# A change to a kernel

A Trainium2 kernel in raw Bass. Each change is traced through the code before it is run; then its result is given, and at the end why.

## The inputs

The reference program's inputs, by name, type and shape:

~~~text
x: float32 [10000, 512]
src: int32 [5000]
dst: int32 [5000]
edge_attr_64: float32 [5000, 64]
L0_gnn_W_e: float32 [64, 512]
L0_gnn_b_e: float32 [512]
L0_gnn_W1: float32 [512, 1024]
L0_gnn_b1: float32 [1024]
L0_gnn_g1: float32 [1024]
L0_gnn_beta1: float32 [1024]
L0_gnn_W2: float32 [1024, 512]
L0_gnn_b2: float32 [512]
L0_gnn_g2: float32 [512]
L0_gnn_beta2: float32 [512]
L0_gnn_eps: float32 []
L0_ffn_controller: float32 [512, 16, 4]
L0_ffn_f1: float32 [512, 16, 4, 32]
L0_ffn_f2: float32 [16, 4, 32, 512]
~~~

## The kernel

This version passes the check below. Parts that the changes do not touch are left out, as marked.

~~~python
import numpy as np
import concourse.bass as bass
from concourse import mybir
from contextlib import ExitStack
F32 = mybir.dt.float32
F32R = mybir.dt.float32r
I32 = mybir.dt.int32
ALU = mybir.AluOpType
ACT = mybir.ActivationFunctionType
AX = mybir.AxisListType
N, H = 10000, 512
E, ED = 5000, 64
P = 128
KH = H // P
# ... lines 15 to 26 stand in the diff
RT = CW // SUB
GT = 16
NE, NS, FF = 16, 4, 32
ES = NE * NS
GB = P // GT
TB = 8
BW = TB * P
NB = -(-N // BW)
F2P = 4
QB = ES // GT
UB = 3
def wait_apart(eng, met, *waits):
    found = [(sem, value if isinstance(value, int) else eng.to_reg(value)) for sem, value in waits]
# ... lines 40 to 335 stand in the diff
    dve.wait_ge(hi_done, k + 1)
    nc_v.tensor_tensor(lo[:, k, :], whole[:, k, :], hi[:, k, :].bitcast(F32), ALU.subtract).then_inc(lo_done, 1)
def product(nc, out, w_hi, w_lo, a_hi, a_lo, chunks, m, ready=None):
    cols = slice(m * P, (m + 1) * P)
    for k in range(chunks):
        if ready:
            ready(k)
        nc.tensor.matmul(out, w_hi[:, k, cols], a_hi[:, k, :], start=(k == 0), stop=False)
        nc.tensor.matmul(out, w_hi[:, k, cols], a_lo[:, k, :], start=False, stop=False)
        last = nc.tensor.matmul(out, w_lo[:, k, cols], a_hi[:, k, :], start=False, stop=(k == chunks - 1))
    return last
def gnn_up(nc, sem, psum, ident, mhalf, x, agg, w1, vec, h1T, stats1, W2, w2):
    with ExitStack() as ctx:
        def sb(name, shape, dt=F32):
            return ctx.enter_context(nc.sbuf_tensor(name, shape, dt))
        whi, wlo = w1["hi"], w1["lo"]
        b1c, epsc, ope = vec["b1"], vec["eps"], sb("one_plus_eps", [P, 1])
        xt = [sb(f"xt{i}", [P, SUB, H]) for i in range(2)]
        at = [sb(f"at{i}", [P, SUB, H]) for i in range(2)]
        ht = sb("ht", [P, SUB, H])
        st = sb("st", [P, SUB, 6])
        mv = sb("mv", [P, SUB, 2])
        ve, rs, rse = sb("ve", [P, SUB]), sb("rs", [P, SUB]), sb("rse", [P, SUB])
        hhi = [sb(f"hhi{i}", [P, KH, CW], F32R) for i in range(2)]
        hlo = [sb(f"hlo{i}", [P, KH, CW], F32R) for i in range(2)]
        h1o = [sb(f"h1o{i}", [P, KF, CW]) for i in range(2)]
        tb, mb = psum[0:KH], psum[4:8]
        w2ld, w2h, w2l = sem("w2_loaded"), sem("w2_hi_done"), sem("w2_lo_done")
# ... lines 364 to 367 left out
        bst, bag, vpe, rst, rsd = sem("xstats"), sem("xmeanvar"), sem("xvar_eps"), sem("xrstd"), sem("xrstd_eps")
        opr = sem("ope_ready")
        nrm, hrd = sem("x_normalized"), sem("h_ready")
        tpr, hir, lor = sem("h_transposed"), sem("h_hi_ready"), sem("h_lo_ready")
        mmr, evr, str_ = sem("h1_psum"), sem("h1_evicted"), sem("h1_stats")
        def span(c):
            return bass.ds(c * CW, CW)
        def chunks(eng, body):
            body(1, 1)
            body(2, 0)
            with eng.Fori(1, (NCH - 2) // 2) as it:
# ... lines 379 to 381 left out
        def static(c, least):
            return isinstance(c, int) and c < least
        with nc.Block() as block:
            @block.sync
            def _(sp):
                def load(c, b):
                    if not static(c, 2):
                        sp.wait_ge(hrd, (c - 1) * SUB)
                    for table, to, done in ((x, xt, ldx), (agg, at, lda)):
                        rows = table[span(c), :].rearrange("(j p) h -> p j h", p=RT)
                        for p0, p1 in ((0, RT // 16 * 16), (RT // 16 * 16, RT)):
                            sp.dma_start(to[b][p0:p1, :, :], rows[p0:p1]).then_inc(done[b], 16)
                def store(c, b):
                    sp.wait_ge(evr, (c + 1) * KF)
                    sp.dma_start(h1T[:, :, span(c)].rearrange("m p n -> p m n"), h1o[b][:, :, :]).then_inc(sto[b], 16)
                load(0, 0)
                load(1, 1)
                sp.dma_start(w2["whole"][:, :, :], W2.rearrange("(k p) n -> p k n", p=P)).then_inc(w2ld, 16)
                load(2, 0)
                store(0, 0)
                with sp.Fori(0, (NCH - 4) // 2) as it:
                    load(it * 2 + 3, 1)
                    store(it * 2 + 1, 1)
                    load(it * 2 + 4, 0)
                    store(it * 2 + 2, 0)
                load(NCH - 1, 1)
                store(NCH - 3, 1)
                store(NCH - 2, 0)
                for m in range(0, KF, 2):
                    sp.wait_ge(evr, (NCH - 1) * KF + m + 2)
                    sp.dma_start(h1T[m:m + 2, :, span(NCH - 1)].rearrange("m p n -> p m n"), h1o[1][:, m:m + 2, :])\
# ... lines 413 to 417 left out
            def _(pool):
                def root(c, b):
                    pool.wait_ge(vpe, c + 1)
                    nc.gpsimd.tensor_tensor(rs[0:RT, :], ve[0:RT, :], mhalf[0:RT, 0:SUB], ALU.pow).then_inc(rst, 1)
                root(0, 0)
                def body(c, b):
                    root(c, b)
                    if isinstance(c, int) and c <= 2:
                        half = range((c - 1) * KF // 2, c * KF // 2)
                        pool.wait_ge(w2ld, 16)
                        for k in half:
                            nc.gpsimd.tensor_copy(w2["hi"][:, k, :], w2["whole"][:, k, :]).then_inc(w2h, 1)
                        for k in half:
                            pool.wait_ge(w2h, k + 1)
                            nc.gpsimd.tensor_tensor(w2["lo"][:, k, :], w2["whole"][:, k, :],
                                                    w2["hi"][:, k, :].bitcast(F32), ALU.subtract).then_inc(w2l, 1)
# ... lines 434 to 436 left out
            def _(dve):
                nc.vector.tensor_scalar_add(ope[:, :], epsc[:, :], 1.0).then_inc(opr, 1)
                dve.wait_ge(opr, 1)
                def prepare(c, b):
                    dve.wait_ge(ldx[b], (c - b) * 16 + 32)
                    for j in range(SUB):
                        nc.vector.bn_stats(st[0:RT, j, :], xt[b][0:RT, j, :]).then_inc(bst, 1)
                    for j in range(SUB):
                        wait_apart(dve, (opr, 1), (bst, c * SUB + j + 1))
                        nc.vector.bn_aggr(mv[0:RT, j, :], st[0:RT, j, :]).then_inc(bag, 1)
                    dve.wait_ge(bag, c * SUB + SUB)
                    nc.vector.tensor_scalar_add(ve[0:RT, :], mv[0:RT, :, 1], EPS).then_inc(vpe, 1)
                    dve.wait_ge(rst, c + 1)
                    nc.vector.tensor_scalar(rse[0:RT, :], rs[0:RT, :], ope[0:RT, 0:1], None, ALU.mult).then_inc(rsd, 1)
                    dve.wait_ge(rsd, c + 1)
                    if not static(c, 1):
                        dve.wait_ge(tpr, c * KH)
                    for j in range(SUB):
                        nc.vector.tensor_scalar(ht[0:RT, j, :], xt[b][0:RT, j, :], mv[0:RT, j, 0:1], rse[0:RT, j:j + 1],
                                                ALU.subtract, ALU.mult).then_inc(nrm, 1)
                    dve.wait_ge(lda[b], (c - b) * 16 + 32)
                    for j in range(SUB):
                        dve.wait_ge(nrm, c * SUB + j + 1)
                        nc.vector.tensor_tensor(ht[0:RT, j, :], ht[0:RT, j, :], at[b][0:RT, j, :], ALU.add).then_inc(hrd, 1)
                def low(c, b):
                    if not static(c, 2):
                        dve.wait_ge(mmr, (c - 1) * KF)
                    for k in range(KH):
                        dve.wait_ge(hir, c * KH + k + 1)
                        nc.vector.tensor_tensor(hlo[b][:, k, :], tb[k][:, 0:CW], hhi[b][:, k, :].bitcast(F32),
                                                ALU.subtract).then_inc(lor, 1)
                def stats(c, b, m0, m1):
                    for m in range(m0, m1):
                        dve.wait_ge(evr, c * KF + m + 1)
                        nc.vector.bn_stats(stats1[:, m, bass.ds(c * 6, 6)], h1o[b][:, m, :]).then_inc(str_, 1)
# ... lines 472 to 482 left out
            def _(act):
                def high(c, b):
                    if not static(c, 2):
                        act.wait_ge(mmr, (c - 1) * KF)
                    for k in range(KH):
                        act.wait_ge(tpr, c * KH + k + 1)
                        nc.scalar.activation(hhi[b][:, k, :], tb[k][:, 0:CW], ACT.Copy).then_inc(hir, 1)
                def evict(c, b, m0, m1):
# ... lines 491 to 496 left out
                    for m in range(m0, m1):
                        act.wait_ge(mmr, c * KF + m + 1)
                        nc.scalar.activation(h1o[b][:, m, :], mb[m % 4][:, 0:CW], ACT.Identity,
                                             bias=b1c[:, m:m + 1]).then_inc(evr, 1)
# ... lines 501 to 508 left out
            def _(pe):
                def turn(c, b):
                    if static(c, 1):
                        for j in range(SUB):
                            pe.wait_ge(hrd, j + 1)
                            for k in range(KH):
                                last = nc.tensor.transpose(tb[k][:, j * RT:(j + 1) * RT],
                                                           ht[0:RT, j, k * P:(k + 1) * P], ident[0:RT, 0:RT])
                                if j == SUB - 1:
                                    last.then_inc(tpr, 1)
                        return
                    pe.wait_ge(hrd, (c + 1) * SUB)
                    pe.wait_ge(lor, c * KH)
                    for k in range(KH):
                        for j in range(SUB):
                            last = nc.tensor.transpose(tb[k][:, j * RT:(j + 1) * RT], ht[0:RT, j, k * P:(k + 1) * P],
                                                       ident[0:RT, 0:RT])
                        last.then_inc(tpr, 1)
# ... lines 527 to 541 left out
    agr, vpe, rst, scr, tmr, shr = sems
# ... lines 543 to 552 left out
def gnn_down(nc, sem, psum, mhalf, h1T, vec, w2, h2T, stats1, stats2):
    with ExitStack() as ctx:
        def sb(name, shape, dt=F32):
            return ctx.enter_context(nc.sbuf_tensor(name, shape, dt))
        whi, wlo = w2["hi"], w2["lo"]
        b2c, gc, bc = vec["b2"], vec["g1"], vec["beta1"]
        mv, ve, rs = sb("mv1", [P, KF, 2]), sb("ve1", [P, KF]), sb("rs1", [P, KF])
        sc, sh = sb("scale1", [P, KF]), sb("shift1", [P, KF])
        h1 = [sb(f"h1in{i}", [P, KF, CW]) for i in range(2)]
        aw = sb("a_whole", [P, KF, CW])
# ... lines 563 to 588 left out
                def load(c, b):
                    if not static(c, 2):
                        sp.wait_ge(hir, (c - 1) * KF)
                    sp.dma_start(h1[b][:, :, :], h1T[:, :, span(c)].rearrange("m p n -> p m n")).then_inc(ldh[b], 16)
# ... lines 593 to 684 left out
def mixture(nc, sem, psum, ident, mhalf, x, h2T, x1d, vec, controller, f1, f2, out, stats2):
    with ExitStack() as ctx:
        def sb(name, shape, dt=F32):
            return ctx.enter_context(nc.sbuf_tensor(name, shape, dt))
# ... lines 689 to 701 left out
        st, mv = sb("st2", [P, 6]), sb("mvx", [P, 2])
        ve, rs = sb("vex", [P, 1]), sb("rsx", [P, 1])
        xn = sb("xn2", [P, H])
# ... lines 705 to 732 left out
        bst, bag, vpe, rst = sem("x1_stats"), sem("x1_meanvar"), sem("x1_var_eps"), sem("x1_rstd")
        xnr, xhr, xlr, t2, xTr = sem("xn2_ready"), sem("xn2_hi_r"), sem("xn2_lo_r"), sem("xn2_transposed"), sem("xn2T_ready")
# ... lines 735 to 758 left out
        def exists(k, j):
            return k is not None and not (isinstance(k, int) and k == NB - 1 and j >= TB)
# ... lines 761 to 814 left out
        with nc.Block() as block:
# ... lines 816 to 942 left out
                def normalize(k, j):
                    t = k * TB + j
                    dve.wait_ge(rst, t + 1)
                    if not static(t, 1):
                        dve.wait_ge(t2, t)
                        dve.wait_ge(xlr, t)
                    nc.vector.tensor_scalar(xn[:, :], x1[j % 2][:, :], mv[:, 0:1], rs[:, 0:1],
                                            ALU.subtract, ALU.mult).then_inc(xnr, 1)
# ... lines 951 to 1072 left out
            def _(pe):
                def turn_g(k, kb, j, rowed):
# ... lines 1075 to 1080 left out
                    for c in range(KH):
                        last = nc.tensor.transpose(bA[:, c * P:(c + 1) * P],
                                                   gT[:, c, (j % 2) * P:(j % 2 + 1) * P], ident[:, :])
                    last.then_inc(t1, 1)
                def turn_x(k, j):
# ... lines 1086 to 1089 left out
                    for c in range(KH):
                        last = nc.tensor.transpose(bB[:, c * P:(c + 1) * P], xn[:, c * P:(c + 1) * P], ident[:, :])
                    last.then_inc(t2, 1)
                def logits(k, j):
# ... lines 1094 to 1100 left out
                    for c in range(KH):
                        last = nc.tensor.matmul(bL, cts[:, c, :], xT[:, c, :], start=(c == 0), stop=(c == KH - 1))
                    last.then_inc(lgp, 1)
                def turn_p(k, j):
# ... lines 1105 to 1107 left out
                    nc.tensor.transpose(bP, pn[j % 2][:, :].bitcast(F32), ident[0:ES, 0:ES]).then_inc(ptp, 1)
# ... lines 1109 to 1124 left out
                def rows(k, kb, j, turned):
                    if k is not None:
                        pe.wait_ge(x1r, k * TB + turned)
                    if not static(kb * TB + j, 1):
                        pe.wait_ge(rr, kb * TB + j)
                    pe.wait_ge(pTr, kb * TB + j + 1)
                    for b in range(QB):
                        last = nc.tensor.matmul(bA[:, b * P:(b + 1) * P], rep[:, b * P:(b + 1) * P], pT[:, j, :],
                                                start=True, stop=True)
                    last.then_inc(rp, 1)
                def inter(kb, u):
# ... lines 1136 to 1143 left out
                    for i in range(NS):
                        e = 4 * b + i
                        last = nc.tensor.matmul(bI[u % UB][32 * i:32 * i + 32, :],
                                                ibd[:, e, j, :, :].rearrange("p s g -> p (s g)"), f2s[:, e, :],
                                                start=True, stop=True)
                    last.then_inc(ip, 1)
# ... lines 1150 to 1159 left out
                def inner(k, h):
# ... lines 1161 to 1164 left out
                    for e in range(8 * h, 8 * h + 8):
                        for c in range(KH):
                            for s in range(NS):
                                es = e * NS + s
                                last = nc.tensor.matmul(
# ... lines 1170 to 1172 left out
                    last.then_inc(inp, 1)
                def body(k, kb):
                    turned, rowed = (0 if static(k, 1) else 2), 0
                    for what, n in schedule(k, kb):
# ... lines 1177 to 1189 left out
                        if what == "rows":
                            rows(k, kb, n, turned)
# ... lines 1192 to 1202 left out
def gnn_mixture(nc, x, src, dst, edge_attr, W_e, b_e, W1, b1, g1, beta1, W2, b2, g2, beta2, eps,
                controller, f1, f2, out):
    agg = nc.dram_tensor("aggregate", [N + TRASH, H], F32, kind="Internal").ap()
    h1T = nc.dram_tensor("h1T", [KF, P, N], F32, kind="Internal").ap()
    h2T = nc.dram_tensor("h2T", [KH, P, N], F32, kind="Internal").ap()
    x1d = nc.dram_tensor("x1", [NB * BW, H], F32, kind="Internal").ap()
    with ExitStack() as ctx:
        psum = [ctx.enter_context(nc.psum_tensor(f"bank{i}", [P, 512], F32)) for i in range(8)]
        ident = ctx.enter_context(nc.sbuf_tensor("ident", [P, P], F32))
        mhalf = ctx.enter_context(nc.sbuf_tensor("mhalf", [P, KF], F32))
        stats2 = ctx.enter_context(nc.sbuf_tensor("stats2", [P, KH, NCH * 6], F32))
        def sem(name):
            return ctx.enter_context(nc.semaphore(name))
        vectors = {"b1": b1, "g1": g1, "beta1": beta1, "b2": b2, "g2": g2, "beta2": beta2, "eps": eps}
        vec = {name: ctx.enter_context(nc.sbuf_tensor(f"{name}_by_channel", [P, max(v.shape[0] // P, 1)], F32))
               for name, v in vectors.items()}
        identity = sem("identity_ready")
        with nc.Block() as block:
            @block.gpsimd
            def _(pool):
                nc.gpsimd.memset(ident[:, :], 0.0).then_inc(identity, 1)
                pool.wait_ge(identity, 1)
                nc.gpsimd.affine_select(out=ident[:, :], in_=ident[:, :], compare_op=ALU.not_equal, fill=1.0,
                                        base=0, pattern=[[-1, P]], channel_multiplier=1).then_inc(identity, 1)
                pool.wait_ge(identity, 2)
                nc.gpsimd.memset(mhalf[:, :], -0.5).then_inc(identity, 1)
                pool.wait_ge(identity, 3)
            @block.tensor
            def _(pe):
                pe.wait_ge(identity, 3)
        with nc.sbuf_tensor("stats1", [P, KF, NCH * 6], F32) as stats1, ExitStack() as second:
            def split_buffers(ctx, name, chunks, width):
                return {part: ctx.enter_context(nc.sbuf_tensor(f"{name}_{part}", [P, chunks, width], F32R))
                        for part in ("hi", "lo")}
            w2 = split_buffers(second, "w2", KF, H)
            with ExitStack() as first:
                w1 = split_buffers(first, "w1", KH, F)
# ... lines 1240 to 1246 stand in the diff
_INS = ["x", "src", "dst", "edge_attr_64", "L0_gnn_W_e", "L0_gnn_b_e", "L0_gnn_W1", "L0_gnn_b1", "L0_gnn_g1",
        "L0_gnn_beta1", "L0_gnn_W2", "L0_gnn_b2", "L0_gnn_g2", "L0_gnn_beta2", "L0_gnn_eps", "L0_ffn_controller",
        "L0_ffn_f1", "L0_ffn_f2"]
def kernel(**inputs):
    import concourse.bacc as _bacc
    from concourse.bass_utils import run_bass_kernel_spmd as _run
    nc = _bacc.Bacc("TRN2", target_bir_lowering=False, num_devices=1)
    arrays, args = {}, []
    for name in _INS:
        a = np.ascontiguousarray(inputs[name])
        if a.ndim == 0:
            a = a.reshape(1)
        arrays[f"in_{name}"] = a
        args.append(nc.dram_tensor(f"in_{name}", a.shape, mybir.dt.from_np(a.dtype), kind="ExternalInput").ap())
    args.append(nc.dram_tensor("out_0", (N, H), F32, kind="ExternalOutput").ap())
    gnn_mixture(nc, *args)
    r = _run(nc, [arrays], core_ids=[0])
    return r.results[0]["out_0"]
~~~

## The check

Each version is built for the chip and then run in the instruction-level simulator with its race detector on. The run must end, and the outputs must be finite and agree with the reference within bounds. A version can fail by a data race, a semaphore race, a deadlock, NaN or inf, wrong values, a read of memory that it has not written, or a refusal by the build. The simulator fills memory that was never written with NaN and refuses most reads of bytes that still belong to an earlier tile. The race detector takes semaphore waits and drains, with what follows from them, as order. Queue order serves between TensorE's matmuls and transposes, except in the row-tile case below; on another engine it does not order a compute instruction's write after an earlier compute instruction's read, whatever the distance. It also counts as data races, when nothing orders them, two engines on one PSUM bank and 32-partition quadrant, reads included; two matmuls from different row tiles of one tiling mode into one bank and quadrant; and two Pool instructions in which different Q7 cores both read or both write the same 16 partitions, the cores being counted from each operand's start partition. A wait on an engine's compute instruction covers its earlier compute instructions. Most reads of SBUF or PSUM bytes last written under another tensor's name are refused, padding included.

## Change 1, to the kernel above

~~~diff
--- before.py
+++ after.py
@@ -15,12 +15,13 @@
 F = 2 * H
 KF = F // P
 EPS = 1e-5
-PAIRS = -(-E // (2 * P))
-ER = E - (PAIRS * 2 - 1) * P
-PU = 4
-ROOTS = 3
+EP, ET = 125, 40
+EW = 4
+EN = ET // EW
+XW, EARLY = 3, 2
 ZQ = 3
-TRASH = 2 * P
+ZC = 2048
+TRASH = EW * P
 CW = 500
 NCH = N // CW
 SUB = 4
@@ -40,296 +41,274 @@
     eng.wait_ge(*met)
     for sem, value in found:
         eng.wait_ge(sem, value)
-def edge_aggregate(nc, sem, psum, ident, x, src, dst, edge_attr, W_e, b_e, agg, W1, w1, vectors, vec):
+def edge_aggregate(nc, sem, psum, ident, x, src, dst, edge_attr, W_e, b_e, agg, W1, w1, vectors, vec, w2):
     with ExitStack() as ctx:
         def sb(name, shape, dt=F32):
             return ctx.enter_context(nc.sbuf_tensor(name, shape, dt))
-        def buffers(name, shape, dt=F32, n=PU):
-            return [sb(f"{name}{i}", shape, dt) for i in range(n)]
-        zeros = sb("zeros", [P, 2048])
+        zeros = sb("zeros", [P, ZC])
         web = sb("web", [ED + 1, H])
-        before = sb("before", [P, 2, 2 * P])
-        trash = sb("trash", [P, 2])
-        mhalf = sb("mhalf_e", [P, 2])
-        eaT = sb("eaT", [ED + 1, PU, 2 * P])
-        dcol, scol = buffers("dcol", [P, 2], I32, PU + 1), buffers("scol", [P, 2], I32, PU + 1)
-        drow, ea = buffers("drow", [P, 2 * P], I32, PU + 1), buffers("ea", [P, 2, ED], F32, PU + 1)
-        xg = buffers("xg", [P, 2, H])
-        dcolf, cnt, away = buffers("dcolf", [P, 2]), buffers("cnt", [P, 2]), buffers("away", [P, 2])
-        sel, scr = buffers("sel", [P, 2, 2 * P]), sb("scr", [P, 2, 2 * P])
-        idx = buffers("idx", [P, 2], I32)
-        st, mv = buffers("est", [P, 2, 6]), buffers("emv", [P, 2, 2])
-        ve, rs, nb = buffers("eve", [P, 2]), buffers("ers", [P, 2]), buffers("enb", [P, 2])
-        xn, pre = buffers("exn", [P, 2, H]), buffers("pre", [P, 2, H])
-        msg, comb = buffers("msg", [P, 2, H]), buffers("comb", [P, 2, H])
-        tp, emb, cps = psum[0:2], psum[2:6], psum[6:8]
+        before = sb("before", [P, EW * EP])
+        trash, mhalf = sb("trash", [P, EW]), sb("mhalf_e", [P, EW])
+        scol, dcol = sb("scol", [EP, ET], I32), sb("dcol", [EP, ET], I32)
+        drow = sb("drow", [P, E], I32)
+        ea = sb("ea", [EP, ET, ED])
+        drowf = [sb(f"drowf{i}", [P, EW * EP]) for i in range(2)]
+        dcolf, cnt = sb("dcolf", [P, ET]), sb("cnt", [P, ET])
+        away, gone = sb("away", [P, ET]), sb("gone", [P, ET])
+        idx = sb("idx", [EP, ET], I32)
+        eaT = sb("eaT", [ED + 1, 2, EW * EP])
+        xg = sb("xg", [P, XW * EW, H])
+        st, mv = sb("est", [P, ET, 6]), sb("emv", [P, ET, 2])
+        ve, rs, nb = sb("eve", [P, ET]), sb("ers", [P, ET]), sb("enb", [P, ET])
+        sel = [[sb(f"sel{i}_{j}", [P, (j + 1) * EP], F32R) for j in range(EW)] for i in range(3)]
+        scr = [sb(f"scr{j}", [P, (j + 1) * EP]) for j in range(EW)]
+        comb = sb("comb", [EP, 2 * EW, H])
+        mhi, mlo = w2["hi"], w2["lo"]
+        tp, emb, cps = psum[0:2], psum[2:5], psum[5:8]
         wld, const = sem("edge_w_loaded"), sem("edge_const")
         zeroed = [sem(f"zeroed{i}") for i in range(ZQ)]
-        vld = sem("vectors_loaded")
-        w1ld, w1h, w1l = sem("w1_loaded"), sem("w1_hi_done"), sem("w1_lo_done")
-        ld = [sem(f"edge_loaded{i}") for i in range(PU + 1)]
-        gat = [sem(f"rows_gathered{i}") for i in range(PU)]
+        vld, w1ld, w1h, w1l = sem("vectors_loaded"), sem("w1_loaded"), sem("w1_hi_done"), sem("w1_lo_done")
+        lds, ldd, ldr, lde = sem("src_loaded"), sem("dst_loaded"), sem("dst_row_loaded"), sem("attr_loaded")
+        gat = [sem(f"rows_gathered{i}") for i in range(XW)]
         sca = sem("rows_added")
-        dcf, sl, ct, aw, ix = sem("dstf"), sem("sel_ready"), sem("cnt_ready"), sem("away_ready"), sem("idx_ready")
+        zr, dcf, drf, sl, ct = sem("zeros_ready"), sem("dstf"), sem("dst_row_f"), sem("sel_ready"), sem("cnt_ready")
+        aw, gn, ix = sem("away_ready"), sem("gone_ready"), sem("idx_ready")
         bst, bag, vpe, rst, nbr = sem("estats"), sem("emeanvar"), sem("evar_eps"), sem("erstd"), sem("emean_rstd")
-        xnr, prr, msr = sem("exn_ready"), sem("pre_ready"), sem("msg_ready")
+        prr, msr, mhr, mlr = sem("pre_ready"), sem("msg_ready"), sem("msg_hi_ready"), sem("msg_lo_ready")
         tpr, etr, emr, cpr, cbr = sem("ea_transposed"), sem("eaT_ready"), sem("emb_ready"), sem("comb_psum"), sem("comb_ready")
-        CONST = 10
-        LOADS = 7 * 16
+        CONST = 6
         flat = agg.rearrange("a b -> (a b)").rearrange("(p c) -> p c", p=P)
         cols = flat.shape[1]
-        pieces = [(c, min(c + 2048, cols)) for c in range(0, cols, 2048)]
-        TURNS = PAIRS // PU
-        def pair_of(it, u):
-            it, u = it + u // PU, u % PU
-            return it * PU + u, u, it
-        def inputs(g, u):
-            return PU if isinstance(g, int) and g == PAIRS - 1 else u
-        def loaded(g, u, it):
-            return (ld[PU], LOADS) if inputs(g, u) == PU else (ld[u], (it + 1) * LOADS)
-        def turns(eng, turn):
-            turn(0)
-            with eng.Fori(1, TURNS - 2) as it:
-                turn(it)
-            turn(TURNS - 2)
-            turn(TURNS - 1)
-        def exists(it, u):
-            return not isinstance(it, int) or it * PU + u < PAIRS
-        def from_(g, least):
-            return not isinstance(g, int) or g >= least
-        def all_zero(eng):
-            for i in range(ZQ):
-                eng.wait_ge(zeroed[i], 16 * len(pieces[i::ZQ]))
-        def load(eng, it, u):
-            g, u, it = pair_of(it, u)
-            i, e0 = inputs(g, u), g * 2 * P
-            if i == u and from_(g, PU):
-                wait_apart(eng, (const, CONST), (ix, 2 * (g - PU + 1)), (gat[u], it * 32), (tpr, g - PU + 1))
-            rows = (P, P) if i == u else (P, ER)
-            for j, p in enumerate(rows):
-                span = bass.ds(e0 + j * P, p)
-                eng.dma_start(scol[i][0:p, j:j + 1], src[span].rearrange("(p a) -> p a", a=1)).then_inc(ld[i], 16)
-                eng.dma_start(dcol[i][0:p, j:j + 1], dst[span].rearrange("(p a) -> p a", a=1)).then_inc(ld[i], 16)
-                eng.dma_start(ea[i][0:p, j, :], edge_attr[span, :]).then_inc(ld[i], 16)
-            eng.dma_start(drow[i][:, 0:sum(rows)], dst[bass.ds(e0, sum(rows))].rearrange("(a p) -> a p", a=1)
-                          .to_broadcast([P, sum(rows)])).then_inc(ld[i], 16)
+        pieces = [(c, min(c + ZC, cols)) for c in range(0, cols, ZC)]
+        def window(w):
+            return range(w * EW, (w + 1) * EW)
+        def slot(t):
+            return t % (XW * EW)
         with nc.Block() as block:
             @block.sync
             def _(sp):
+                sp.dma_start(scol[:, :], src.rearrange("(p i) -> p i", i=ET)).then_inc(lds, 16)
+                sp.dma_start(dcol[:, :], dst.rearrange("(p i) -> p i", i=ET)).then_inc(ldd, 16)
+                sp.dma_start(drow[:, :], dst.rearrange("(a e) -> a e", a=1).to_broadcast([P, E])).then_inc(ldr, 16)
+                attr = edge_attr.rearrange("(p i) d -> p i d", i=ET)
+                for p0, p1 in ((0, EP // 16 * 16), (EP // 16 * 16, EP)):
+                    sp.dma_start(ea[p0:p1, :, :], attr[p0:p1]).then_inc(lde, 16)
                 sp.dma_start(web[0:ED, :], W_e).then_inc(wld, 16)
                 sp.dma_start(web[ED:ED + 1, :], b_e.rearrange("(a n) -> a n", a=1)).then_inc(wld, 16)
-                sp.wait_ge(const, 1)
+                sp.wait_ge(zr, 1)
                 for i, (c0, c1) in enumerate(pieces):
                     if i >= ZQ:
                         sp.wait_ge(zeroed[i % ZQ], 16 * (i // ZQ))
                     sp.dma_start(flat[:, c0:c1], zeros[:, 0:c1 - c0]).then_inc(zeroed[i % ZQ], 16)
-                sp.wait_ge(const, CONST)
-                load(sp, TURNS - 1, PU - 1)
-                def turn(it):
-                    for u in range(PU):
-                        if exists(it, u + PU + 1):
-                            load(sp, it, u + PU)
-                    if isinstance(it, int) and it == 0:
-                        sp.dma_start(w1["whole"][:, :, :], W1.rearrange("(k p) n -> p k n", p=P)).then_inc(w1ld, 16)
-                        with nc.allow_non_contiguous_dma(reason="vectors by channel"):
-                            for name in ("b1", "g1", "beta1", "b2", "g2", "beta2"):
-                                sp.dma_start(vec[name][:, :], vectors[name].rearrange("(m p) -> p m", p=P)).then_inc(vld, 16)
-                        sp.dma_start(vec["eps"][:, :], vectors["eps"].rearrange("(a n) -> a n", a=1).to_broadcast([P, 1]))\
-                            .then_inc(vld, 16)
-                turns(sp, turn)
+                for i in range(ZQ):
+                    sp.wait_ge(zeroed[i], 16 * len(pieces[i::ZQ]))
+                sp.dma_start(w1["whole"][:, :, :], W1.rearrange("(k p) n -> p k n", p=P)).then_inc(w1ld, 16)
+                with nc.allow_non_contiguous_dma(reason="vectors by channel"):
+                    for name in ("b1", "g1", "beta1", "b2", "g2", "beta2"):
+                        sp.dma_start(vec[name][:, :], vectors[name].rearrange("(m p) -> p m", p=P)).then_inc(vld, 16)
+                sp.dma_start(vec["eps"][:, :], vectors["eps"].rearrange("(a n) -> a n", a=1).to_broadcast([P, 1]))\
+                    .then_inc(vld, 16)
                 sp.wait_ge(vld, 16 * len(vec))
-                sp.wait_ge(sca, 32 * PAIRS)
-                all_zero(sp)
+                sp.wait_ge(sca, 16 * ET)
             @block.scalar
             def _(act):
-                def attributes(it, u):
-                    g, u, it = pair_of(it, u)
-                    act.wait_ge(tpr, g + 1)
-                    if from_(g, PU):
-                        act.wait_ge(emr, 2 * (g - PU + 1))
-                    nc.scalar.activation(eaT[0:ED, u, :], tp[u % 2][0:ED, 0:2 * P], ACT.Copy).then_inc(etr, 1)
-                def normalize(it, u):
-                    g, u, it = pair_of(it, u)
-                    act.wait_ge(nbr, g + 1)
-                    if from_(g, PU):
-                        act.wait_ge(prr, 2 * (g - PU + 1))
-                    for j in range(2):
-                        nc.scalar.activation(xn[u][:, j, :], xg[u][:, j, :], ACT.Identity, bias=nb[u][:, j:j + 1],
-                                             scale=rs[u][:, j:j + 1]).then_inc(xnr, 1)
-                def turn(it):
-                    for u in range(PU):
-                        g, _, _ = pair_of(it, u)
-                        if exists(it, u + 1):
-                            attributes(it, u + 1)
-                        for j in range(2):
-                            act.wait_ge(prr, 2 * g + j + 1)
-                            if from_(g, PU) and j == 0:
-                                act.wait_ge(cpr, 2 * (g - PU + 1))
-                            nc.scalar.activation(msg[u][:, j, :], pre[u][:, j, :], ACT.Relu).then_inc(msr, 1)
-                        if exists(it, u + 1):
-                            normalize(it, u + 1)
-                        for j in range(2):
-                            act.wait_ge(cpr, 2 * g + j + 1)
-                            if from_(g, PU) and j == 0:
-                                act.wait_ge(sca, (g - PU + 1) * 32)
-                            nc.scalar.activation(comb[u][:, j, :], cps[j][:, :], ACT.Copy).then_inc(cbr, 1)
-                for u in range(PU):
-                    load(act, 0, u)
+                def rows(w):
+                    act.wait_ge(ldr, 16)
+                    if w >= 2:
+                        act.wait_ge(sl, EW * (w - 1))
+                    nc.scalar.activation(drowf[w % 2][:, :].rearrange("p (i q) -> p i q", q=EP),
+                                         drow[:, :].rearrange("p (q i) -> p i q", i=ET)[:, w * EW:(w + 1) * EW, :],
+                                         ACT.Copy).then_inc(drf, 1)
+                def attributes(w):
+                    act.wait_ge(tpr, w + 1)
+                    if w >= 2:
+                        act.wait_ge(emr, EW * (w - 1))
+                    nc.scalar.activation(eaT[0:ED, w % 2, :], tp[w % 2][0:ED, 0:EW * EP], ACT.Copy).then_inc(etr, 1)
+                def messages(w):
+                    for t in window(w):
+                        s = slot(t)
+                        act.wait_ge(prr, t + 1)
+                        nc.scalar.activation(xg[0:EP, s, :], xg[0:EP, s, :], ACT.Relu, bias=nb[0:EP, t:t + 1]).then_inc(msr, 1)
+                        act.wait_ge(msr, t + 1)
+                        if w >= 2:
+                            act.wait_ge(cpr, EW * (w - 1))
+                        nc.scalar.activation(mhi[0:EP, t % (2 * EW), :], xg[0:EP, s, :], ACT.Copy).then_inc(mhr, 1)
+                def collect(w):
+                    if w >= 2:
+                        act.wait_ge(sca, 16 * EW * (w - 1))
+                    for t in window(w):
+                        act.wait_ge(cpr, t + 1)
+                        nc.scalar.activation(comb[:, t % (2 * EW), :], cps[t % 3][0:EP, :], ACT.Copy).then_inc(cbr, 1)
+                rows(0)
+                rows(1)
                 act.wait_ge(const, CONST)
-                attributes(0, 0)
-                normalize(0, 0)
-                turns(act, turn)
+                attributes(0)
+                for w in range(EN):
+                    if w + 2 < EN:
+                        rows(w + 2)
+                    if w + 1 < EN:
+                        attributes(w + 1)
+                    messages(w)
+                    if w >= 1:
+                        collect(w - 1)
+                collect(EN - 1)
             @block.gpsimd
             def _(pool):
-                nc.gpsimd.memset(zeros[:, :], 0.0).then_inc(const, 1)
-                nc.gpsimd.memset(before[:, :, :], 1.0).then_inc(const, 1)
-                pool.wait_ge(const, 2)
-                nc.gpsimd.affine_select(out=before[:, :, :], in_=before[:, :, :], compare_op=ALU.is_gt, fill=0.0,
-                                        base=0, pattern=[[P, 2], [-1, 2 * P]], channel_multiplier=1).then_inc(const, 1)
-                nc.gpsimd.iota(trash[:, :], pattern=[[P, 2]], base=N, channel_multiplier=1,
+                nc.gpsimd.memset(before[:, :], 1.0).then_inc(const, 1)
+                pool.wait_ge(const, 1)
+                nc.gpsimd.affine_select(out=before[:, :], in_=before[:, :], compare_op=ALU.is_gt, fill=0.0,
+                                        base=(EW - 1) * EP, pattern=[[-1, EW * EP]], channel_multiplier=1).then_inc(const, 1)
+                nc.gpsimd.iota(trash[:, :], pattern=[[P, EW]], base=N, channel_multiplier=1,
                                allow_small_or_imprecise_dtypes=True).then_inc(const, 1)
-                nc.gpsimd.iota(dcol[PU][:, :], pattern=[[P, 2]], base=N, channel_multiplier=1).then_inc(const, 1)
-                nc.gpsimd.iota(drow[PU][:, :], pattern=[[1, 2 * P]], base=N, channel_multiplier=0).then_inc(const, 1)
-                nc.gpsimd.memset(scol[PU][:, :], 0).then_inc(const, 1)
-                nc.gpsimd.memset(ea[PU][:, :, :], 0.0).then_inc(const, 1)
-                pool.wait_ge(const, 8)
                 nc.gpsimd.memset(mhalf[:, :], -0.5).then_inc(const, 1)
-                pool.wait_ge(const, 9)
+                pool.wait_ge(const, 4)
                 nc.gpsimd.memset(eaT[ED:ED + 1, :, :], 1.0).then_inc(const, 1)
+                pool.wait_ge(const, 5)
+                nc.gpsimd.memset(cnt[:, :], 0.0).then_inc(const, 1)
                 pool.wait_ge(const, CONST)
-                def gather(it, u):
-                    g, u, it = pair_of(it, u)
-                    free = [(xnr, 2 * (g - PU + 1))] if from_(g, PU) else []
-                    wait_apart(pool, (const, CONST), loaded(g, u, it), *free)
-                    for j in range(2):
+                def gather(w):
+                    if w >= XW:
+                        pool.wait_ge(mhr, EW * (w - XW + 1))
+                        pool.wait_ge(mlr, EW * (w - XW + 1))
+                    for t in window(w):
                         nc.gpsimd.indirect_dma_start(
-                            out=xg[u][:, j, :], out_offset=None, in_=x, in_offset=bass.IndirectOffsetOnAxis(
-                                ap=scol[inputs(g, u)][:, j:j + 1], axis=0)).then_inc(gat[u], 16)
-                def root(it, u):
-                    g, u, it = pair_of(it, u)
-                    pool.wait_ge(vpe, g + 1)
-                    nc.gpsimd.tensor_tensor(rs[u][:, :], ve[u][:, :], mhalf[:, :], ALU.pow).then_inc(rst, 1)
-                def scatter(it, u):
-                    g, u, it = pair_of(it, u)
-                    earlier = [(sca, g * 32)] if from_(g, 1) else []
-                    wait_apart(pool, (const, CONST), (cbr, 2 * (g + 1)), *earlier)
-                    for j in range(2):
+                            out=xg[0:EP, slot(t), :], out_offset=None, in_=x, in_offset=bass.IndirectOffsetOnAxis(
+                                ap=scol[:, t:t + 1], axis=0)).then_inc(gat[w % XW], 16)
+                def root(w):
+                    a, b = w * EW, (w + 1) * EW
+                    pool.wait_ge(vpe, w + 1)
+                    nc.gpsimd.tensor_tensor(rs[0:EP, a:b], ve[0:EP, a:b], mhalf[0:EP, :], ALU.pow).then_inc(rst, 1)
+                def scatter(w):
+                    pool.wait_ge(ix, w + 1)
+                    if w >= 1:
+                        pool.wait_ge(sca, 16 * EW * w)
+                    for t in window(w):
+                        pool.wait_ge(cbr, t + 1)
                         nc.gpsimd.indirect_dma_start(
-                            out=agg, out_offset=bass.IndirectOffsetOnAxis(ap=idx[u][:, j:j + 1], axis=0),
-                            in_=comb[u][:, j, :], in_offset=None, compute_op=ALU.add).then_inc(sca, 16)
-                for u in range(PU):
-                    gather(0, u)
-                    if 1 <= u <= ROOTS:
-                        root(0, u - 1)
-                all_zero(pool)
-                def turn(it):
-                    for u in range(PU):
-                        scatter(it, u)
-                        if exists(it, u + PU):
-                            gather(it, u + PU)
-                        if exists(it, u + ROOTS):
-                            root(it, u + ROOTS)
-                turns(pool, turn)
+                            out=agg, out_offset=bass.IndirectOffsetOnAxis(ap=idx[:, t:t + 1], axis=0),
+                            in_=comb[:, t % (2 * EW), :], in_offset=None, compute_op=ALU.add).then_inc(sca, 16)
+                pool.wait_ge(lds, 16)
+                for w in range(XW):
+                    gather(w)
+                for w in range(XW):
+                    root(w)
+                for w in range(XW, XW + EARLY):
+                    gather(w)
+                    root(w)
+                for i in range(ZQ):
+                    pool.wait_ge(zeroed[i], 16 * len(pieces[i::ZQ]))
+                for w in range(EN):
+                    scatter(w)
+                    if w + XW + EARLY < EN:
+                        gather(w + XW + EARLY)
+                        root(w + XW + EARLY)
             @block.vector
             def _(dve):
+                nc.vector.memset(zeros[:, :], 0.0).then_inc(zr, 1)
+                dve.wait_ge(ldd, 16)
+                nc.vector.tensor_copy(dcolf[0:EP, :], dcol[:, :]).then_inc(dcf, 1)
+                dve.wait_ge(dcf, 1)
                 dve.wait_ge(const, CONST)
-                def front(it, u):
-                    g, u, it = pair_of(it, u)
-                    i = inputs(g, u)
-                    dve.wait_ge(*loaded(g, u, it))
-                    if from_(g, PU):
-                        dve.wait_ge(sca, (g - PU + 1) * 32)
-                        dve.wait_ge(cpr, 2 * (g - PU + 1))
-                    nc.vector.tensor_copy(dcolf[u][:, :], dcol[i][:, :]).then_inc(dcf, 1)
-                    dve.wait_ge(dcf, g + 1)
-                    for j in range(2):
-                        nc.vector.tensor_scalar(sel[u][:, j, :], drow[i][:, :], dcolf[u][:, j:j + 1], None,
-                                                ALU.is_equal).then_inc(sl, 1)
-                    nc.vector.tensor_tensor(away[u][:, :], trash[:, :], dcolf[u][:, :], ALU.subtract).then_inc(aw, 1)
-                    for j in range(2):
-                        wait_apart(dve, (const, CONST), (sl, 2 * g + j + 1))
-                        nc.vector.tensor_tensor_reduce(out=scr[:, j, :], in0=sel[u][:, j, :], in1=before[:, j, :],
-                                                       scale=1.0, scalar=0.0, op0=ALU.mult, op1=ALU.max,
-                                                       accum_out=cnt[u][:, j:j + 1]).then_inc(ct, 1)
-                    dve.wait_ge(gat[u], (it + 1) * 32)
-                    for j in range(2):
-                        nc.vector.bn_stats(st[u][:, j, :], xg[u][:, j, :]).then_inc(bst, 1)
-                    dve.wait_ge(aw, g + 1)
-                    for j in range(2):
-                        dve.wait_ge(ct, 2 * g + j + 1)
-                        nc.vector.scalar_tensor_tensor(out=idx[u][:, j:j + 1], in0=away[u][:, j:j + 1],
-                                                       scalar=cnt[u][:, j:j + 1], in1=dcolf[u][:, j:j + 1],
-                                                       op0=ALU.mult, op1=ALU.add).then_inc(ix, 1)
-                    for j in range(2):
-                        wait_apart(dve, (const, CONST), (bst, 2 * g + j + 1))
-                        nc.vector.bn_aggr(mv[u][:, j, :], st[u][:, j, :]).then_inc(bag, 1)
-                    dve.wait_ge(bag, 2 * (g + 1))
-                    nc.vector.tensor_scalar_add(ve[u][:, :], mv[u][:, :, 1], EPS).then_inc(vpe, 1)
-                def shift(it, u):
-                    g, u, it = pair_of(it, u)
-                    dve.wait_ge(rst, g + 1)
-                    nc.vector.scalar_tensor_tensor(out=nb[u][:, :], in0=mv[u][:, :, 0], scalar=-1.0, in1=rs[u][:, :],
+                def matches(w):
+                    a, b = w * EW, (w + 1) * EW
+                    dve.wait_ge(drf, w + 1)
+                    if w >= 3:
+                        dve.wait_ge(cpr, EW * (w - 2))
+                    for t in window(w):
+                        i = t % EW
+                        nc.vector.tensor_scalar(sel[w % 3][i][0:EP, :], drowf[w % 2][0:EP, 0:(i + 1) * EP],
+                                                dcolf[0:EP, t:t + 1], None, ALU.is_equal).then_inc(sl, 1)
+                    nc.vector.tensor_tensor(away[0:EP, a:b], trash[0:EP, :], dcolf[0:EP, a:b], ALU.subtract).then_inc(aw, 1)
+                    for t in window(w):
+                        i = t % EW
+                        dve.wait_ge(sl, t + 1)
+                        nc.vector.tensor_tensor_reduce(out=scr[i][0:EP, :], in0=sel[w % 3][i][0:EP, :].bitcast(F32),
+                                                       in1=before[0:EP, (EW - 1 - i) * EP:EW * EP], scale=1.0, scalar=0.0,
+                                                       op0=ALU.mult, op1=ALU.max, accum_out=cnt[0:EP, t:t + 1]).then_inc(ct, 1)
+                    dve.wait_ge(aw, w + 1)
+                    dve.wait_ge(ct, b)
+                    nc.vector.tensor_tensor(gone[0:EP, a:b], away[0:EP, a:b], cnt[0:EP, a:b], ALU.mult).then_inc(gn, 1)
+                    dve.wait_ge(gn, w + 1)
+                    nc.vector.tensor_tensor(idx[:, a:b], gone[0:EP, a:b], dcolf[0:EP, a:b], ALU.add).then_inc(ix, 1)
+                def statistics(w):
+                    a, b = w * EW, (w + 1) * EW
+                    dve.wait_ge(gat[w % XW], 16 * EW * (w // XW + 1))
+                    for t in window(w):
+                        nc.vector.bn_stats(st[0:EP, t, :], xg[0:EP, slot(t), :]).then_inc(bst, 1)
+                    for t in window(w):
+                        dve.wait_ge(bst, t + 1)
+                        nc.vector.bn_aggr(mv[0:EP, t, :], st[0:EP, t, :]).then_inc(bag, 1)
+                    dve.wait_ge(bag, b)
+                    nc.vector.tensor_scalar_add(ve[0:EP, a:b], mv[0:EP, a:b, 1], EPS).then_inc(vpe, 1)
+                def combine(w):
+                    a, b = w * EW, (w + 1) * EW
+                    dve.wait_ge(rst, w + 1)
+                    nc.vector.scalar_tensor_tensor(out=nb[0:EP, a:b], in0=mv[0:EP, a:b, 0], scalar=-1.0, in1=rs[0:EP, a:b],
                                                    op0=ALU.mult, op1=ALU.mult).then_inc(nbr, 1)
-                def add(it, u):
-                    g, u, it = pair_of(it, u)
-                    for j in range(2):
-                        dve.wait_ge(xnr, 2 * g + j + 1)
-                        dve.wait_ge(emr, 2 * g + j + 1)
-                        if from_(g, PU) and j == 0:
-                            dve.wait_ge(msr, 2 * (g - PU + 1))
-                        nc.vector.tensor_tensor(pre[u][:, j, :], xn[u][:, j, :], emb[2 * (u % 2) + j][:, :],
-                                                ALU.add).then_inc(prr, 1)
-                def turn(it):
-                    for u in range(PU):
-                        if exists(it, u + 1):
-                            shift(it, u + 1)
-                        add(it, u)
-                        if exists(it, u + 2):
-                            front(it, u + 2)
-                    if isinstance(it, int) and it == TURNS - 2:
-                        dve.wait_ge(w1ld, 16)
-                        for k in range(KH):
-                            split_weight(nc.vector, w1["whole"], w1["hi"], w1["lo"], w1h, w1l, k)
-                front(0, 0)
-                front(0, 1)
-                shift(0, 0)
-                turns(dve, turn)
+                    dve.wait_ge(nbr, w + 1)
+                    for t in window(w):
+                        dve.wait_ge(emr, t + 1)
+                        nc.vector.scalar_tensor_tensor(out=xg[0:EP, slot(t), :], in0=xg[0:EP, slot(t), :],
+                                                       scalar=rs[0:EP, t:t + 1], in1=emb[t % 3][0:EP, :],
+                                                       op0=ALU.mult, op1=ALU.add).then_inc(prr, 1)
+                    if w >= 2:
+                        dve.wait_ge(cpr, EW * (w - 1))
+                    for t in window(w):
+                        dve.wait_ge(mhr, t + 1)
+                        nc.vector.tensor_tensor(mlo[0:EP, t % (2 * EW), :], xg[0:EP, slot(t), :],
+                                                mhi[0:EP, t % (2 * EW), :].bitcast(F32), ALU.subtract).then_inc(mlr, 1)
+                matches(0)
+                statistics(0)
+                for w in range(EN):
+                    if w + 1 < EN:
+                        matches(w + 1)
+                        statistics(w + 1)
+                    combine(w)
+                dve.wait_ge(w1ld, 16)
+                for k in range(KH):
+                    split_weight(nc.vector, w1["whole"], w1["hi"], w1["lo"], w1h, w1l, k)
                 dve.wait_ge(w1l, KH)
             @block.tensor
             def _(pe):
-                def embed(it, u):
-                    g, u, it = pair_of(it, u)
-                    free = [(etr, g - 1)] if from_(g, 2) else []
-                    wait_apart(pe, (const, CONST), loaded(g, u, it), *free)
-                    for j in range(2):
-                        last = nc.tensor.transpose(tp[u % 2][0:ED, j * P:(j + 1) * P], ea[inputs(g, u)][:, j, :],
-                                                   ident[:, :])
+                def turn(w):
+                    if w >= 2:
+                        pe.wait_ge(etr, w - 1)
+                    for t in window(w):
+                        j = t % EW
+                        last = nc.tensor.transpose(tp[w % 2][0:ED, j * EP:(j + 1) * EP], ea[:, t, :], ident[0:EP, 0:EP])
                     last.then_inc(tpr, 1)
-                    pe.wait_ge(etr, g + 1)
-                    if from_(g, 2):
-                        pe.wait_ge(prr, 2 * (g - 1))
-                    for j in range(2):
-                        nc.tensor.matmul(emb[2 * (u % 2) + j][:, :], eaT[:, u, j * P:(j + 1) * P], web[:, :],
+                def embed(w):
+                    pe.wait_ge(etr, w + 1)
+                    for t in window(w):
+                        j = t % EW
+                        if t >= 3:
+                            pe.wait_ge(prr, t - 2)
+                        nc.tensor.matmul(emb[t % 3][0:EP, :], eaT[:, w % 2, j * EP:(j + 1) * EP], web[:, :],
                                          start=True, stop=True).then_inc(emr, 1)
-                def combine(it, u):
-                    g, u, it = pair_of(it, u)
-                    pe.wait_ge(msr, 2 * (g + 1))
-                    for j in range(2):
-                        if from_(g, 1):
-                            pe.wait_ge(cbr, 2 * (g - 1) + j + 1)
-                        for i in range(2):
-                            last = nc.tensor.matmul(cps[j][:, :], sel[u][:, i, j * P:(j + 1) * P], msg[u][:, i, :],
-                                                    start=(i == 0), stop=(i == 1))
+                def add_up(w):
+                    pe.wait_ge(mlr, EW * (w + 1))
+                    for t in window(w):
+                        j = t % EW
+                        if t >= 3:
+                            pe.wait_ge(cbr, t - 2)
+                        for i in range(j, EW):
+                            s = (w % 2) * EW + i
+                            pick = sel[w % 3][i][0:EP, j * EP:(j + 1) * EP]
+                            nc.tensor.matmul(cps[t % 3][0:EP, :], pick, mhi[0:EP, s, :], start=(i == j), stop=False)
+                            last = nc.tensor.matmul(cps[t % 3][0:EP, :], pick, mlo[0:EP, s, :], start=False,
+                                                    stop=(i == EW - 1))
                         last.then_inc(cpr, 1)
-                def turn(it):
-                    for u in range(PU):
-                        if exists(it, u + 1):
-                            embed(it, u + 1)
-                        combine(it, u)
+                pe.wait_ge(lde, 32)
+                turn(0)
                 pe.wait_ge(wld, 32)
                 pe.wait_ge(const, CONST)
-                embed(0, 0)
-                turns(pe, turn)
+                for w in range(EN):
+                    if w + 1 < EN:
+                        turn(w + 1)
+                    embed(w)
+                    if w >= 1:
+                        add_up(w - 1)
+                add_up(EN - 1)
 def split_weight(dve, whole, hi, lo, hi_done, lo_done, k):
     nc_v = dve
     nc_v.tensor_copy(hi[:, k, :], whole[:, k, :]).then_inc(hi_done, 1)
@@ -1240,7 +1219,7 @@
                 whole = first.enter_context(nc.sbuf_tensor("weight_whole", [P, KH * F], F32))
                 w1["whole"] = whole[:, :].rearrange("p (k n) -> p k n", k=KH)
                 w2["whole"] = whole[:, :].rearrange("p (k n) -> p k n", k=KF)
-                edge_aggregate(nc, sem, psum, ident, x, src, dst, edge_attr, W_e, b_e, agg, W1, w1, vectors, vec)
+                edge_aggregate(nc, sem, psum, ident, x, src, dst, edge_attr, W_e, b_e, agg, W1, w1, vectors, vec, w2)
                 gnn_up(nc, sem, psum, ident, mhalf, x, agg, w1, vec, h1T, stats1, W2, w2)
             gnn_down(nc, sem, psum, mhalf, h1T, vec, w2, h2T, stats1, stats2)
         mixture(nc, sem, psum, ident, mhalf, x, h2T, x1d, vec, controller, f1, f2, out, stats2)
~~~

### Trace

1. Hunks in order.
 - Constants: EP=125, ET=40, EW=4, EN=10, XW=3, EARLY=2, ZC=2048, TRASH=512. PAIRS, ER, PU and ROOTS go.
 - `edge_aggregate` buffers: whole-input `scol`, `dcol`, `drow`, `ea`; rings `drowf` (2), `eaT` (2), `xg` (12 slots), `sel` (3), `comb` (8). `w2["hi"]`/`["lo"]` serve as message buffers. PSUM: tp 0-1, emb 2-4, cps 5-7.
 - sync, scalar, gpsimd, vector and tensor bodies: rewritten as static windows of four tiles.
 - The call passes `w2`.

2. Space. The edge phase takes zeros 8192, web 2048, before 2000, drow 20000, ea 10240, drowf 4000, eaT 4000, xg 24576, sel 15000, scr 5000, comb 16384 and smalls near 2900, or 114,352 bytes. Outside it stand w2 parts 32768, w1 parts 32768, whole 16384, stats 5760 and about 700, or 88,372. The total is 202,724. The Trainium skill's SBUF page gives about 208 KiB (212,992) usable, so it fits with about 10 KB spare.

3. Index algebra. Tile t holds edges 40p+t. `drow` viewed as "(q i) -> p i q" yields dst[40q+t], matching `dcol`. For i=3 the `before` slice starts at column 0 and holds 1 where 375+p-c>0. For i=0 it starts at 375 and holds 1 where p>c. Hence cnt=1 exactly when an earlier (tile, row) in the window has the same destination. Output tile j sums i=j..3, so a first occurrence gets every match. Does tile 0 miss anything? No, its loop covers all four.

4. Destinations. `idx = away*cnt + dcolf`, giving dst or N+128i+p. The maximum is 10000+384+124=10508, below 10512. Indices are unique over the window's four scatters, and `sca, 16 * EW * w` orders windows. The flat view has 10512*512/128=42048 columns, giving 21 pieces, seven per zeroed semaphore. Pool waits for all before scatter(0).

5. Constants on Pool. memset(1), affine_select(2), iota(3), mhalf(4), eaT row(5), cnt(6) make CONST=6. Does the eaT memset at partition 64 clash with other cores' writes there? `pool.wait_ge(const, 4)` precedes it and `pool.wait_ge(const, 5)` follows it. `before` is read by affine_select after const 1. This closes.

6. `drowf`. rows(2) waits sl>=4, the four reads of window 0; rows(9) waits sl>=32, windows 0..7. DVE waits drf w+1. `scr[i]` is rewritten one window later, after `dve.wait_ge(ct, b)`. `sel[w % 3]` for w=3 waits cpr>=4, after PE's window 0; w=9 waits cpr>=28, windows 0..6. This closes.

7. `xg` in place. Could the DVE write overtake the `bn_stats` read? `dve.wait_ge(bst, t + 1)` comes first. ACT's Relu waits prr t+1, and its bias `nb` was completed before prr through nbr. The hi copy waits msr, and DVE's lo waits mhr t+1. gather(3) refills slots 0..3 after mhr>=4 and mlr>=4; gather(9) waits 28 on both, windows 0..6. gat[w%3] waits are 64, 128, and 256 for w=9; its next increments follow mlr, hence that wait. No partial count can satisfy it early.

8. `mhi`, `mlo`: slots t%8. Window 2 writes after cpr>=4. That cpr implies mlr>=4, so DVE's own reads of `mhi` are over too. PE reads after mlr 4(w+1); mlr follows mhr, so the hi part is covered. The w2 tensors keep their names, shape [P,8,512], and only rows 0:125 written here are read here. gnn_up writes the full tensors before its reads of them.

9. PSUM. emb[t%3]: `prr, t - 2` means tiles through t-3 are read. cps[t%3]: `cbr, t - 2` likewise. tp[w%2]: turn(2) waits etr>=1. eaT[w%2]: attributes(2) waits emr>=4. For j=3 the group has i=3 only, start on hi and stop on lo. Each group opens its own bank, so no `first_mm` clears a neighbour's bits. Everything starts at row tile 0. `comb`: collect(2) waits sca>=64, and scatter(1) is not issued before the same 64, so the count is exact.

10. Deadlock, early trips. root(2) needs statistics(2), after combine(0), which needs only rst 1 and embed(0). root(3) needs matches(3), hence cpr 4: add_up(0) runs in PE trip 1 and collect(0) in ACT trip 1 needs no sca. root(4) needs cpr 8: add_up(1) and collect(1), again without sca. Then scatter(0) issues. root(5) needs cpr 12, so collect(2) and sca 64, already issued by scatter(0).

11. Deadlock, middle and end. root(6) needs cpr 16, collect(3), sca 128, which scatter(1) supplies just before. The last gather is 9, at w=4, waiting mhr 28 and mlr 28: combine(6) needs rst 7, available, and cpr 20; collect(4) needs sca 192 = scatter(2). statistics(9) waits on that gather while DVE has finished combine(7); rst 8 and 9 were issued. The ACT and PE pair also moves: attributes(w+1) needs turn(w+1), behind add_up(w-2), whose collect sits in ACT trip w-1. The cycle suspicion closes.

12. Loads. `lde` 32 is two DMAs, `wld` 32 two, `lds`, `ldd`, `ldr` 16 one each, all waited in full before use. `zr` comes from DVE's first instruction. SP ends on sca 640 = 16*40 and all vectors. DVE waits `w1ld` before splitting.

13. Operands. Transposes are [125,64] with ident[0:125,0:125]. Embedding is K=65 from partition 0. `sel` is written as F32R and picked at 125 odd columns, with a 512-wide moving operand. The Trainium skill does not say whether an odd F32R stationary width is refused. `drow` int32 into an ACT Copy is a plain conversion; values below 2^24 stay exact. `idx` gets integral values.

14. Arithmetic. nb=-mean*rstd; x*rs+emb, then Relu with bias nb, equals relu(normalized+embedding). The hi plus lo split keeps precision.

15. Forecast. No fault was found. The riskiest access is the reuse of `xg` slots by gathers while ACT and DVE work in place, closed by `pool.wait_ge(mlr, EW * (w - XW + 1))` with its mhr partner. The residue is builder acceptance of the 125-column F32R operand. A pass is expected.

Verdict before the run: it passes the check (chance of passing: 82 in 100).

### Result

The version passed the check. It also gave the right result on a Trainium2 chip.

## Why change 1 passed

A near version failed with a data race:

~~~text
RaceCondition: Serialization hazard (Pool instruction with Q7 core 4 writing SBUF partitions 64-79 then Pool instruction with Q7 core 0 writing SBUF partitions 64-79): the earlier instruction is Pool instruction #13 and engine Pool is only synchronized with Pool instructions through #9 when the current instruction issues; two Q7 cores both reading, or both writing, the same 16 SBUF partitions at the same time can corrupt data and hang the Pool engine (seen on trn2 hardware). Make the Pool engine wait for the earlier instruction's completion before it issues the current one.
Earlier instruction:
[cut]
~~~

From that version to this one (the hunks that bear on the fault; 4 others are left out):

~~~diff
--- before.py
+++ after.py
@@ -162,5 +162,7 @@
                                allow_small_or_imprecise_dtypes=True).then_inc(const, 1)
                 nc.gpsimd.memset(mhalf[:, :], -0.5).then_inc(const, 1)
+                pool.wait_ge(const, 4)
                 nc.gpsimd.memset(eaT[ED:ED + 1, :, :], 1.0).then_inc(const, 1)
+                pool.wait_ge(const, 5)
                 nc.gpsimd.memset(cnt[:, :], 0.0).then_inc(const, 1)
                 pool.wait_ge(const, CONST)
~~~

The easiest break is the Pool setup. Cores are counted from the operand's start partition. `eaT[ED:ED+1, :, :]` starts at partition 64, so core 0 writes there. The neighbouring memsets of `mhalf` and `cnt` start at 0, so core 4 writes 64-79. `pool.wait_ge(const, 4)` finishes the earlier four instructions before the `eaT` memset, and `pool.wait_ge(const, 5)` finishes that memset before `cnt`.

The near version lacks both waits. Its message has core 4 write 64-79, then core 0, which fits a full-height write followed by the `eaT` memset. The part of the message shown names no operand; instruction #13 is likely the `mhalf` memset just before. The opposite order, `eaT` then `cnt`, is what the second wait covers; a version lacking only that wait is not run.

The deciding rule comes from the message: two Q7 cores may not both write the same 16 partitions unordered. The Trainium skill's GPSIMD page agrees that consecutive Pool instructions are no barrier between cores. The old kernel had `pool.wait_ge(const, 9)` before its `eaT` memset, and `wait_ge(const, CONST)` after it.

The remaining rings close by counts: `xg` refills wait on `mhr` and `mlr`, the reuse of `comb` waits on `sca`.

The trace in hindsight. The forecast was right. Step 5 decided it: it asked about the partition-64 memset and closed both sides with the waits on 4 and 5.

One step is false. Step 10 says combine(0) "needs only rst 1 and embed(0)"; it also waits `mhr` 1 to 4, which ACT's messages(0) supplies after `prr`, so the deadlock result stands.

The other counts recompute, among them 202,724 bytes, 10508 under 10512, 21 pieces, and `gat` 256 for window 9. Step 13's doubt about a 125-column F32R operand is settled by the pass and the chip run. Step 15 named `xg` reuse as riskiest, while the near failure lay in step 5's place. Step 8's claim that gnn_up fills the full w2 tensors rests in part on a left-out line, the call that runs Pool's `body` for chunks 1 and 2.

To carry over. When Pool setup instructions are rewritten, compare the start partitions of neighbouring operands, and check that a completion wait stands on both sides of a write that starts at a different partition and shares a 16-partition block with its neighbours.
